# A change to a kernel

A Trainium2 kernel in Tile for eight cores. Each change is traced through the code before it is run; then its result is given, and at the end why.

## The inputs

From the reference program:

~~~python
kernel_name = 'mk_adaln_d1_jaxref_r4_376f7b'
~~~

The reference program's inputs, by name, type and shape, before any split over the cores:

~~~text
L0_attn_x: bfloat16 [1, 2048, 512]
L0_attn_Q_w: bfloat16 [16, 512, 128]
L0_attn_Q_b: bfloat16 [16, 128]
L0_attn_K_w: bfloat16 [16, 512, 128]
L0_attn_K_b: bfloat16 [16, 128]
L0_attn_V_w: bfloat16 [16, 512, 128]
L0_attn_V_b: bfloat16 [16, 128]
L0_attn_O_w: bfloat16 [16, 128, 512]
L0_attn_O_b: bfloat16 [512]
L0_ffn_Wr: bfloat16 [512, 64]
L0_ffn_router_bias: bfloat16 [64]
L0_ffn_Wg: bfloat16 [64, 512, 128]
L0_ffn_Wu: bfloat16 [64, 512, 128]
L0_ffn_Wd: bfloat16 [64, 128, 512]
L0_ffn_Sg: bfloat16 [2, 512, 512]
L0_ffn_Su: bfloat16 [2, 512, 512]
L0_ffn_Sd: bfloat16 [2, 512, 512]
L0_c: bfloat16 [1, 512]
L0_wmod: bfloat16 [512, 3072]
~~~

## The kernel

This version passes the check below.

~~~python
import math
import concourse.bass as bass
from concourse import mybir
from concourse.libnrt import PhysicalAddress
from concourse.replica_groups import get_dma_mask_from_physical, logical_to_physical_core_id
BF = mybir.dt.bfloat16
FH = mybir.dt.float16
F32 = mybir.dt.float32
I32 = mybir.dt.int32
I16 = mybir.dt.int16
AF = mybir.ActivationFunctionType
ALU = mybir.AluOpType
AX = mybir.AxisListType
G8 = [list(range(8))]
ALL = ("core_a", "core_b", "hbm")
def input_shard_spec():
    s = {}
    for n in ("Q", "K", "V"):
        s[f"L0_attn_{n}_w"] = (ALL, None, None)
        s[f"L0_attn_{n}_b"] = (ALL, None)
    for n in ("Wg", "Wu", "Wd"):
        s[f"L0_ffn_{n}"] = (ALL, None, None)
    return s
def kernel(tc, ins, outs):
    nc = tc.nc
    pid = nc.sync.partition_id()
    with tc.sbuf_pool(name="fl", bufs=1) as flp:
        flag = flp.tile([1, 1], I32, name="flag")
        body(tc, ins, outs, pid, flag, False)
        v = nc.values_load(flag[0:1, 0:1], min_val=0, max_val=1)
        with tc.If(v > 0):
            body(tc, ins, outs, pid, flag, True)
def body(tc, ins, outs, pid, flag, slow):
    nc = tc.nc
    V, S, P, T = nc.vector, nc.scalar, nc.gpsimd, nc.tensor
    out = outs[0]
    g = lambda n: ins["L0_" + n]
    x = g("attn_x")
    d_all = nc.dram_tensor("d_alls" if slow else "d_all", [2048, 512], FH)
    d_snd = nc.dram_tensor("d_snds" if slow else "d_snd", [2048, 512], BF)
    SC = 1.0 / math.sqrt(128.0)
    with tc.sbuf_pool(name="c", bufs=1) as c, tc.sbuf_pool(name="w", bufs=1 if slow else 2) as w, \
         tc.sbuf_pool(name="rg", bufs=1) as rg, tc.sbuf_pool(name="fw", bufs=3) as fw, tc.sbuf_pool(name="pp", bufs=1 if slow else 4) as pp, \
         tc.psum_pool(name="psS", bufs=3) as psS, tc.psum_pool(name="psO", bufs=2) as psO, tc.psum_pool(name="psM", bufs=3) as psM:
        def mm(shape=(128, 512), dt=F32):
            return psM.tile(list(shape), dt, name="mm", tag="mm")
        cT = c.tile([128, 4], BF, name="cT")
        nc.scalar.dma_start(out=cT[:], in_=g("c")[0].rearrange("(p k) -> p k", k=4))
        xc = [rg.tile([128, 4, 512], BF, name=f"xc{j}", offset=24576 + 4096 * j) for j in range(4)]
        xv = x[0].rearrange("(j t p) d -> j p t d", p=128, t=4)
        nc.sync.dma_start(out=xc[0][:, 0:2], in_=xv[0][:, 0:2])
        nc.sync.dma_start(out=xc[0][:, 2:4], in_=xv[0][:, 2:4])
        wm = [rg.tile([128, 4, 1024], BF, name="wma", offset=0), rg.tile([128, 4, 2048], BF, name="wmb", offset=8192)]
        wmv = g("wmod").rearrange("(p k) n -> p k n", k=4)
        nc.sync.dma_start(out=wm[0][:], in_=wmv[:, :, 0:1024])
        wq = rg.tile([128, 2, 4, 128], BF, name="wq", offset=82176)
        wk = rg.tile([128, 2, 4, 128], BF, name="wk", offset=84224)
        wv = rg.tile([128, 2, 4, 128], BF, name="wv", offset=86272)
        for wt, n in ((wq, "Q"), (wk, "K"), (wv, "V")):
            nc.sync.dma_start(out=wt[:], in_=g(f"attn_{n}_w").rearrange("h (p k) d -> p h k d", k=4))
        nc.sync.dma_start(out=xc[1][:], in_=xv[1])
        bc = c.tile([128, 3, 2], BF, name="bc")
        with nc.allow_non_contiguous_dma(reason="small"):
            for i, n in enumerate("QKV"):
                nc.scalar.dma_start(out=bc[:, i, :], in_=g(f"attn_{n}_b").rearrange("h d -> d h"))
        for j in range(2, 4):
            nc.sync.dma_start(out=xc[j][:], in_=xv[j])
        nc.sync.dma_start(out=wm[1][:], in_=wmv[:, :, 1024:3072])
        hs = c.tile([128, 2, 4, 256], BF, name="hs")
        xo = hs[:, 0].rearrange("p (a c) b -> p a (c b)", a=2)
        for j in range(4):
            nc.sync.dma_start(out=xo[(j % 2) * 64:(j % 2) * 64 + 64, j // 2, :],
                              in_=x[0][bass.ds(pid * 64 + 512 * j, 64), :])
        obc = c.tile([128, 4], BF, name="obc")
        nc.sync.dma_start(out=obc[:], in_=g("attn_O_b").rearrange("(p k) -> p k", k=4))
        rbb = c.tile([128, 64], BF, name="rbb")
        nc.sync.dma_start(out=rbb[:], in_=g("ffn_router_bias")[:].unsqueeze(0).to_broadcast([128, 64]))
        wr = c.tile([128, 4, 64], BF, name="wr")
        nc.sync.dma_start(out=wr[:], in_=g("ffn_Wr").rearrange("(p k) e -> p k e", k=4))
        ow = c.tile([128, 16, 512], BF, name="ow")
        nc.sync.dma_start(out=ow[:], in_=g("attn_O_w").rearrange("h d m -> d h m"))
        if not slow:
            zt = c.tile([128, 512], BF, name="zt")
            P.memset(zt[:], 0.0)
            nc.sync.dma_start(out=d_snd[:, :].rearrange("(t p) d -> p t d", p=128), in_=zt[:].unsqueeze(1).to_broadcast([128, 16, 512]))
        ident = c.tile([128, 128], BF, name="ident")
        ones = c.tile([128, 128], BF, name="ones")
        V.memset(ones[:], 1.0)
        identh = c.tile([128, 128], FH, name="identh")
        P.affine_select(out=ident[:], in_=ones[:], pattern=[[1, 128]], compare_op=ALU.is_equal, fill=0.0, base=0, channel_multiplier=-1)
        V.tensor_copy(identh[:], ident[:])
        T1 = c.tile([128, 128], BF, name="T1")
        P.affine_select(out=T1[:], in_=ones[:], pattern=[[1, 128]], compare_op=ALU.is_ge, fill=0.0, base=0, channel_multiplier=-1)
        P.memset(T1[0:64, 64:128], 0.0)
        T2 = c.tile([128, 128], BF, name="T2")
        P.memset(T2[:], 0.0)
        P.memset(T2[0:64, 0:64], 1.0)
        P.memset(T2[64:128, 64:128], 1.0)
        T3 = c.tile([128, 128], BF, name="T3")
        P.memset(T3[:], 0.0)
        P.memset(T3[0:64, 64:128], 1.0)
        i16_ = c.tile([128, 16], I32, name="i16_")
        P.iota(i16_[:], pattern=[[1, 16]], base=0, channel_multiplier=0)
        io64 = c.tile([128, 64], F32, name="io64")
        P.iota(io64[:], pattern=[[1, 64]], base=0, channel_multiplier=0, allow_small_or_imprecise_dtypes=True)
        iop = c.tile([128, 1], F32, name="iop")
        P.iota(iop[:], pattern=[[0, 1]], base=0, channel_multiplier=1, allow_small_or_imprecise_dtypes=True)
        if slow:
            io2k = c.tile([128, 2048], I16, name="io2k")
            P.iota(io2k[:], pattern=[[1, 2048]], base=0, channel_multiplier=0, allow_small_or_imprecise_dtypes=True)
        hib = c.tile([128, 2, 64], BF, name="hib")
        P.iota(hib[:].rearrange("p a (r e) -> p a r e", e=8), pattern=[[8, 2], [1, 8], [0, 8]], base=0, channel_multiplier=0, allow_small_or_imprecise_dtypes=True)
        I16_8 = c.tile([128, 16, 8], I16, name="I16_8")
        P.iota(I16_8[:], pattern=[[8, 16], [0, 8]], base=0, channel_multiplier=0)
        I8_64 = c.tile([128, 8, 64], I16, name="I8_64")
        P.iota(I8_64[:], pattern=[[1, 8], [0, 64]], base=0, channel_multiplier=0)
        pm = c.tile([128, 1], I32, name="pm")
        P.iota(pm[:], pattern=[[0, 1]], base=0, channel_multiplier=1)
        pm8 = c.tile([128, 1], I32, name="pm8")
        V.tensor_scalar(out=pm8[:], in0=pm[:], scalar1=7, scalar2=None, op0=ALU.bitwise_and)
        pd8 = c.tile([128, 1], I32, name="pd8")
        V.tensor_scalar(out=pd8[:], in0=pm[:], scalar1=3, scalar2=None, op0=ALU.arith_shift_right)
        Em = c.tile([128, 8, 128], BF, name="Em")
        P.memset(Em[:], 0.0)
        with nc.allow_low_precision(reason="zeros and ones"):
            for s2 in range(8):
                V.tensor_tensor(out=Em[:, s2, :].rearrange("p (a b) -> p a b", b=8)[:, :, s2], in0=i16_[:], in1=pd8[:].to_broadcast([128, 16]), op=ALU.is_equal)
        mk2 = c.tile([128, 8], F32, name="mk2")
        V.tensor_tensor(out=mk2[:], in0=i16_[:, 0:8], in1=pm8[:].to_broadcast([128, 8]), op=ALU.is_equal)
        mk1 = c.tile([128, 8], F32, name="mk1")
        V.tensor_copy(mk1[:], mk2[:])
        TT = c.tile([128, 2, 128], BF, name="TT")
        P.affine_select(out=TT[:, 0, :], in_=ones[:], pattern=[[1, 128]], compare_op=ALU.is_ge, fill=0.0, base=-1, channel_multiplier=-1)
        P.affine_select(out=TT[:, 1, :], in_=ones[:], pattern=[[1, 128]], compare_op=ALU.is_ge, fill=0.0, base=0, channel_multiplier=-1)
        nhalf = c.tile([128, 4], F32, name="nhalf")
        P.memset(nhalf[:], -0.5)
        none_ = c.tile([128, 1], F32, name="none_")
        P.memset(none_[:], -1.0)
        th = w.tile([128, 4], F32, name="th")
        S.activation(th[:], cT[:], AF.Tanh, scale=0.5)
        cs = c.tile([128, 4], F32, name="cs")
        V.tensor_scalar(out=cs[:], in0=th[:], scalar1=0.5, scalar2=0.5, op0=ALU.mult, op1=ALU.add)
        V.tensor_tensor(out=cs[:], in0=cs[:], in1=cT[:], op=ALU.mult)
        csh = c.tile([128, 4, 2], BF, name="csh")
        V.tensor_copy(csh[:, :, 0], cs[:])
        V.tensor_tensor(out=csh[:, :, 1], in0=cs[:], in1=csh[:, :, 0], op=ALU.subtract)
        def st4(ap):
            return ap.rearrange("q (p k) -> q p k", k=4)
        def modcol(vec, add1, name):
            r = c.tile([128, 4], F32, name=name)
            ps = mm((128, 4, 2))
            for dc in range(4):
                for k in range(4):
                    T.matmul(ps[:, dc, :], lhsT=st4(wm[vec > 1][:, k, vec % 2 * 512 if vec < 2 else vec * 512 - 1024:][:, 0:512])[:, :, dc],
                             rhs=csh[:, k, :], start=(k == 0), stop=(k == 3))
            t0 = w.tile([128, 4], F32, name="mct")
            V.tensor_scalar(out=t0[:], in0=ps[:, :, 0], scalar1=add1, scalar2=None, op0=ALU.add)
            V.tensor_tensor(out=r[:], in0=t0[:], in1=ps[:, :, 1], op=ALU.add)
            return r
        sa = modcol(0, 0.0, "sa")
        ca = modcol(1, 1.0, "ca")
        hT = rg.tile([128, 4, 2048], FH, name="hT", offset=40960)
        qT = rg.tile([128, 2, 2048], FH, name="qT", offset=57344)
        kT = rg.tile([128, 2, 2048], FH, name="kT", offset=65536)
        va = rg.tile([128, 16, 2, 130], FH, name="va", offset=73728)
        P.memset(va[:, :, :, 128:130], 1.0)
        bcf = c.tile([128, 3, 2], F32, name="bcf")
        qbf, kbf, vbf = bcf[:, 0], bcf[:, 1], bcf[:, 2]
        ri_all = c.tile([128, 32], F32, name="ri_all")
        def rstd_of(mv, n):
            ve = w.tile([128, 4], F32, name="ve")
            P.tensor_scalar(out=ve[:, 0:n], in0=mv[:, 0:n, 1], scalar1=1e-5, scalar2=None, op0=ALU.add)
            rs = w.tile([128, 4], F32, name="rs")
            P.tensor_tensor(out=rs[:, 0:n], in0=ve[:, 0:n], in1=nhalf[:, 0:n], op=ALU.pow)
            return rs
        def affine(dst, src, sc, bi, act):
            if act:
                S.activation(dst, src, AF.Identity, scale=sc, bias=bi)
            elif sc is None:
                V.tensor_scalar(out=dst, in0=src, scalar1=bi, scalar2=None, op0=ALU.add)
            else:
                V.tensor_scalar(out=dst, in0=src, scalar1=sc, scalar2=bi, op0=ALU.mult, op1=ALU.add)
        def ln1(j):
            st = w.tile([128, 4, 6], F32, name="st")
            mv = w.tile([128, 4, 2], F32, name="mv")
            for t in range(4):
                V.bn_stats(st[:, t, :], xc[j][:, t, :])
                V.bn_aggr(mv[:, t, :], st[:, t, :])
            if j == 0:
                rs2 = [rstd_of(mv[:, 0:2, :], 2), rstd_of(mv[:, 2:4, :], 2)]
                rs = [rs2[t // 2][:, t % 2:t % 2 + 1] for t in range(4)]
            else:
                rs4 = rstd_of(mv, 4)
                rs = [rs4[:, t:t + 1] for t in range(4)]
            xh = rg.tile([128, 4, 512], FH, name=f"xh{j}", offset=88320 + 4096 * (j % 2))
            for t in range(4):
                V.tensor_scalar(out=xh[:, t, :], in0=xc[j][:, t, :], scalar1=mv[:, t, 0:1], scalar2=rs[t],
                                op0=ALU.subtract, op1=ALU.mult)
            return xh
        def stage1(j, xh):
            js = slice(j * 512, j * 512 + 512)
            def tr(k):
                ps = mm((128, 512), FH)
                for t in range(4):
                    T.transpose(ps[:, t * 128:t * 128 + 128], st4(xh[:, t, :])[:, :, k], identh[:])
                affine(hT[:, k, js], ps[:], ca[:, k:k + 1], sa[:, k:k + 1], k % 2 == 0 if j < 3 else False)
            def qk(h, wt, bf, dst, act):
                ps = mm()
                for k in range(4):
                    T.matmul(ps[:], lhsT=wt[:, h, k, :], rhs=hT[:, k, js], start=(k == 0), stop=(k == 3))
                if act:
                    S.activation(dst[:, h, js], ps[:], AF.Identity, bias=bf[:, h:h + 1])
                else:
                    affine(dst[:, h, js], ps[:], None, bf[:, h:h + 1], False)
            def vu(t2):
                ps = mm()
                for t in (2 * t2, 2 * t2 + 1):
                    for k in range(4):
                        T.matmul(ps[:, (t % 2) * 256:(t % 2) * 256 + 256], lhsT=hT[:, k, j * 512 + t * 128: j * 512 + t * 128 + 128],
                                 rhs=wv[:, :, k, :], start=(k == 0), stop=(k == 3))
                dst = va[:, 4 * j + 2 * t2:4 * j + 2 * t2 + 2, :, 0:128]
                src = ps[:].rearrange("p (t h d) -> p t h d", t=2, h=2)
                if t2 == 0 and j < 2:
                    S.copy(dst, src)
                else:
                    V.tensor_copy(dst, src)
            u = [lambda k=k: tr(k) for k in range(4)]
            u += [lambda: qk(0, wq, qbf, qT, j < 2), lambda: qk(0, wk, kbf, kT, False), lambda: vu(0), lambda: vu(1),
                  lambda: qk(1, wq, qbf, qT, j < 2), lambda: qk(1, wk, kbf, kT, False)]
            return u
        snd = [c.tile([128, 8, 2, 2, 64], FH, name=f"snd{a}") for a in range(2)]
        def attn_out(j, h, On):
            ps = mm((128, 512), FH)
            for b in range(4):
                T.transpose(ps[:, b * 128:b * 128 + 128], On[b // 2][:, b % 2, :], identh[:])
            affine(snd[j // 2][:, :, h, j % 2, :], ps[:].rearrange("p (r i) -> p r i", r=8), None, vbf[:, h:h + 1], False)
        def evac_O(j, h, O, bb, On):
            c0 = (j * 2 + h) * 4 + 2 * bb
            V.reciprocal(ri_all[:, c0:c0 + 2], O[:, :, 128])
            for b in range(2):
                if b == 0:
                    S.activation(On[:, b, :], O[:, b, 0:128], AF.Copy, scale=ri_all[:, c0 + b:c0 + b + 1])
                else:
                    V.tensor_scalar(out=On[:, b, :], in0=O[:, b, 0:128], scalar1=ri_all[:, c0 + b:c0 + b + 1], scalar2=None, op0=ALU.mult)
        def attn(j, h):
            groups = [[(4 * j, 0, 0)], [(4 * j + 1, 128, 0), (4 * j + 3, 384, 384)], [(4 * j + 2, 256, 0)]]
            groups += [[(kb, 0, 0)] for kb in range(4 * j)]
            last = {b: len(groups) - 1 for b in range(2)}
            st = {"O": None, "seen": set()}
            def score(gr):
                tot = gr[-1][2] + 512 - gr[-1][1]
                Sp = psS.tile([128, 512], F32, name="Sp", tag="Sp")
                for kb, qs, off in gr:
                    T.matmul(Sp[:, off:off + 512 - qs], lhsT=kT[:, h, kb * 128:kb * 128 + 128],
                             rhs=qT[:, h, j * 512 + qs:j * 512 + 512], start=True, stop=True)
                Pt = pp.tile([128, 512], FH, name="Pt")
                S.activation(Pt[:, 0:tot], Sp[:, 0:tot], AF.Exp, scale=SC, bias=none_[:])
                for kb, qs, off in gr:
                    if kb >= 4 * j:
                        P.affine_select(out=Pt[:, off:off + 128], in_=Pt[:, off:off + 128], pattern=[[1, 128]],
                                        compare_op=ALU.is_ge, fill=0.0, base=0, channel_multiplier=-1)
                return Pt
            def value(gi, gr, Pt):
                if st["O"] is None:
                    st["O"] = [psO.tile([128, 2, 130], F32, name="O", tag="O") for _ in range(2)]
                O = st["O"]
                for kb, qs, off in gr:
                    for b in range(qs // 128, 4):
                        bb = b // 2
                        T.matmul(O[bb][:, b % 2, 0:129], lhsT=Pt[:, off + b * 128 - qs:off + b * 128 - qs + 128],
                                 rhs=va[:, kb, h, 0:129], start=bb not in st["seen"], stop=(gi == len(groups) - 1),
                                 skip_group_check=True)
                        st["seen"].add(bb)
            def fin_():
                On = [w.tile([128, 2, 128], FH, name=f"On{bb}", tag="On", bufs=4) for bb in range(2)]
                for bb in range(2):
                    evac_O(j, h, st["O"][bb], bb, On[bb])
                return On
            return groups, score, value, fin_
        def attn_all(j, fill):
            seq = []
            for h in range(2):
                groups, score, value, fin_ = attn(j, h)
                for gi, gr in enumerate(groups):
                    seq.append((h, gi, gr, score, value, fin_, gi == len(groups) - 1))
            AHEAD = 3
            Pts = {}
            pend = []
            nf = 0
            for i in range(len(seq) + AHEAD):
                if i < len(seq):
                    h, gi, gr, score, value, fin_, lst = seq[i]
                    Pts[i] = score(gr)
                if i >= AHEAD:
                    h, gi, gr, score, value, fin_, lst = seq[i - AHEAD]
                    value(gi, gr, Pts.pop(i - AHEAD))
                    if pend and i - AHEAD >= pend[0][2] + 3:
                        h0, On, _ = pend.pop(0)
                        attn_out(j, h0, On)
                    if lst:
                        pend.append((h, fin_(), i - AHEAD))
                want = (i + 1) * len(fill) // len(seq)
                while nf < min(want, len(fill)):
                    fill[nf]()
                    nf += 1
            for h0, On, _ in pend:
                attn_out(j, h0, On)
        def attn_slow(j, h):
            On = [w.tile([128, 2, 128], FH, name=f"On{bb}", tag="On", bufs=4) for bb in range(2)]
            for b in range(4):
                n = (4 * j + b + 1) * 128
                q0 = j * 512 + b * 128
                Ss = rg.tile([128, 2048], F32, name=f"Ss{j}{h}{b}", offset=88320)
                for o in range(0, n, 512):
                    m = min(512, n - o)
                    Sp = psS.tile([128, 512], F32, name="Sp", tag="Sp")
                    T.matmul(Sp[:, 0:m], lhsT=qT[:, h, q0:q0 + 128], rhs=kT[:, h, o:o + m], start=True, stop=True)
                    V.tensor_scalar(out=Ss[:, o:o + m], in0=Sp[:, 0:m], scalar1=SC, scalar2=None, op0=ALU.mult)
                P.affine_select(out=Ss[:, n - 128:n], in_=Ss[:, n - 128:n], pattern=[[-1, 128]], compare_op=ALU.is_ge,
                                fill=-100000.0, base=0, channel_multiplier=1)
                mx = w.tile([128, 1], F32, name="mx")
                V.tensor_reduce(out=mx[:], in_=Ss[:, 0:n], axis=AX.X, op=ALU.max)
                V.tensor_scalar(out=mx[:], in0=mx[:], scalar1=-1.0, scalar2=None, op0=ALU.mult)
                Pq = pp.tile([128, 2048], FH, name="Pq")
                S.activation(Pq[:, 0:n], Ss[:, 0:n], AF.Exp, bias=mx[:])
                O = psO.tile([128, 2, 130], F32, name="O", tag="O")
                for kb in range(n // 128):
                    ps = mm((128, 512), FH)
                    T.transpose(ps[:, 0:128], Pq[:, kb * 128:kb * 128 + 128], identh[:])
                    pT = w.tile([128, 128], FH, name="pT")
                    V.tensor_copy(pT[:], ps[:, 0:128])
                    T.matmul(O[:, 0, 0:129], lhsT=pT[:], rhs=va[:, kb, h, 0:129], start=(kb == 0), stop=(kb == n // 128 - 1))
                V.reciprocal(ri_all[:, b:b + 1], O[:, 0, 128:129])
                V.tensor_scalar(out=On[b // 2][:, b % 2, :], in0=O[:, 0, 0:128], scalar1=ri_all[:, b:b + 1], scalar2=None, op0=ALU.mult)
            attn_out(j, h, On)
        rows = c.tile([128, 5, 512], F32, name="rows")
        ga, gb, cbB, sbB = (rows[:, i, :] for i in range(4))
        rowd = nc.dram_tensor("rowds" if slow else "rowd", [5, 512], F32)
        def modrows():
            mc = c.tile([128, 5, 4], F32, name="mc")
            for i, vec in ((0, 2), (1, 5)):
                r = modcol(vec, 0.0, f"g{vec}")
                m1 = w.tile([128, 4], F32, name="m1")
                V.scalar_tensor_tensor(out=m1[:], in0=r[:], scalar=-1.0, in1=r[:], op0=ALU.mult, op1=ALU.max)
                V.tensor_scalar(out=m1[:], in0=m1[:], scalar1=0.25, scalar2=None, op0=ALU.max)
                m2 = w.tile([128, 4], F32, name="m2")
                V.tensor_scalar(out=m2[:], in0=r[:], scalar1=0.0, scalar2=2.0, op0=ALU.is_ge, op1=ALU.mult)
                V.scalar_tensor_tensor(out=mc[:, i, :], in0=m2[:], scalar=-1.0, in1=m1[:], op0=ALU.add, op1=ALU.mult)
            V.tensor_copy(mc[:, 2, :], modcol(4, 1.0, "cb")[:])
            V.tensor_copy(mc[:, 3, :], modcol(3, 0.0, "sb")[:])
            V.tensor_tensor(out=mc[:, 4, :], in0=mc[:, 0, :], in1=obc[:], op=ALU.mult)
            nc.sync.dma_start(out=rowd[:, :].rearrange("v (p k) -> p v k", k=4), in_=mc[:])
            nc.sync.dma_start(out=rows[:].rearrange("p v d -> p (v d)"), in_=rowd[:, :].flatten().unsqueeze(0).to_broadcast([128, 2560]))
        owf = ow[:].bitcast(FH)
        sdf, edf = [None], [None]
        def fold_o():
            for r in range(16):
                (V if r % 2 else P).tensor_tensor(out=owf[:, r, :], in0=ow[:, r, :], in1=ga, op=ALU.mult)
        def fold_s():
            sdf[0] = sd[:].bitcast(FH)
            for s_ in range(2):
                for hc in range(4):
                    V.tensor_tensor(out=sdf[0][:, s_, hc, :], in0=sd[:, s_, hc, :], in1=gb, op=ALU.mult)
        def fold_e():
            edf[0] = ed[:].bitcast(FH)
            for e in range(8):
                V.tensor_tensor(out=edf[0][:, e, :], in0=ed[:, e, :], in1=gb, op=ALU.mult)
        def xb_prep():
            for a in range(2):
                P.tensor_tensor(out=xb[:, a, :], in0=rows[:, 4, :], in1=xo[:, a, :], op=ALU.add)
            V.tensor_copy(rb[:], rbb[:])
        rc = [c.tile([128, 8, 2, 2, 64], FH, name=f"rc{a}") for a in range(2)]
        xb = c.tile([128, 2, 512], F32, name="xb")
        x2 = [c.tile([128, 512], F32, name=f"x2_{a}") for a in range(2)]
        n2 = [c.tile([128, 512], FH, name=f"n2_{a}") for a in range(2)]
        h2T = c.tile([128, 4, 256], FH, name="h2T")
        GS = [c.tile([128, 8, 8], F32, name=f"GS{a}") for a in range(2)]
        GR = [c.tile([128, 8, 8], F32, name=f"GR{a}") for a in range(2)]
        rb = c.tile([128, 64], F32, name="rb")
        lg = [c.tile([128, 68], F32, name=f"lg{a}") for a in range(2)]
        for a in range(2):
            P.memset(lg[a][:, 64:68], 1e30)
        rc8 = [c.tile([128, 8], BF, name=f"rc8_{a}") for a in range(2)]
        def exch(o, i, shared, pat, kind):
            with tc.collective(replica_groups=G8, shared_outs=[shared], sems=1) as cc:
                (r,) = cc.sems
                cc.remote_dma_broadcast_einops(o, i, remote_sem=r, **{kind: pat})
                cc.wait_inc(r, 16, acquire=[shared])
        def a2a(a):
            exch(rc[a][:].rearrange("p r h j i -> p r (h j i)"), snd[a][:].rearrange("p r h j i -> p r (h j i)"),
                 rc[a][:], "R p S f -> S p R f", "rearrange")
        def owner(a, mid=None):
            ps = mm()
            for r in range(8):
                for h in range(2):
                    T.matmul(ps[:], lhsT=rc[a][:, r, h].rearrange("p j i -> p (j i)"), rhs=(owf if a else ow)[:, 2 * r + h, :],
                             start=(r == 0 and h == 0), stop=(r == 7 and h == 1))
            if a:
                V.tensor_tensor(out=x2[a][:], in0=ps[:], in1=xb[:, a, :], op=ALU.add)
            else:
                V.tensor_tensor(out=x2[a][:], in0=ps[:], in1=ga, op=ALU.mult)
                V.tensor_tensor(out=x2[a][:], in0=x2[a][:], in1=xb[:, a, :], op=ALU.add)
            st = w.tile([128, 1, 6], F32, name="st2")
            mv = w.tile([128, 1, 2], F32, name="mv2")
            V.bn_stats(st[:, 0, :], x2[a][:])
            V.bn_aggr(mv[:, 0, :], st[:, 0, :])
            rs = rstd_of(mv, 1)
            t1 = fw.tile([128, 512], F32, name="t1", tag="f512")
            V.scalar_tensor_tensor(out=t1[:], in0=x2[a][:], scalar=mv[:, 0, 0:1], in1=cbB, op0=ALU.subtract, op1=ALU.mult)
            h2f = fw.tile([128, 512], F32, name="h2f", tag="f512")
            V.scalar_tensor_tensor(out=h2f[:], in0=t1[:], scalar=rs[:, 0:1], in1=sbB, op0=ALU.mult, op1=ALU.add)
            S.copy(n2[a][:], h2f[:])
            hl = w.tile([128, 512], FH, name="hl")
            V.tensor_tensor(out=hl[:], in0=h2f[:], in1=n2[a][:], op=ALU.subtract)
            if mid:
                mid()
            pth = mm((128, 512), FH)
            ptl = mm((128, 512), FH)
            for src, pt in ((n2[a], pth), (hl, ptl)):
                for k in range(4):
                    T.transpose(pt[:, k * 128:k * 128 + 128], st4(src[:])[:, :, k], identh[:])
            hh = h2T[:, :, a * 128:a * 128 + 128]
            S.copy(hh, pth[:].rearrange("p (k t) -> p k t", k=4))
            hl2 = w.tile([128, 4, 128], FH, name="hl2")
            V.tensor_copy(hl2[:], ptl[:].rearrange("p (k t) -> p k t", k=4))
            lp = mm((128, 64))
            for k in range(4):
                T.matmul(lp[:], lhsT=hh[:, k, :], rhs=wr[:, k, :], start=(k == 0), stop=False)
            for k in range(4):
                T.matmul(lp[:], lhsT=hl2[:, k, :], rhs=wr[:, k, :], start=False, stop=(k == 3))
            V.tensor_tensor(out=lg[a][:, 0:64], in0=lp[:], in1=rb[:], op=ALU.add)
            m8 = w.tile([128, 8], F32, name="m8")
            V.max(m8[:], lg[a][:, 0:64])
            m8b = w.tile([128, 8], F32, name="m8b")
            P.memset(m8b[:, 4:8], 1e30)
            V.tensor_copy(m8b[:, 0:4], m8[:, 0:4])
            rp = w.tile([128, 68], F32, name="rp")
            V.match_replace(rp[:], m8b[:], lg[a][:], -3e38)
            mk = w.tile([128, 64], F32, name="mk")
            V.tensor_scalar(out=mk[:], in0=rp[:, 0:64], scalar1=-3e38, scalar2=None, op0=ALU.is_equal)
            if not slow:
                with nc.allow_low_precision(reason="counts up to 4"):
                    V.tensor_reduce(out=rc8[a][:], in_=mk[:].rearrange("p (c e) -> p c e", e=8), axis=AX.X, op=ALU.add)
            nm = w.tile([128, 1], F32, name="nm")
            V.tensor_scalar(out=nm[:], in0=m8[:, 0:1], scalar1=-1.0, scalar2=None, op0=ALU.mult)
            ee = w.tile([128, 64], F32, name="ee")
            S.activation(ee[:], lg[a][:, 0:64], AF.Exp, bias=nm[:])
            e4 = w.tile([128, 4], F32, name="e4")
            den = w.tile([128, 1], F32, name="den")
            S.activation(e4[:], m8[:, 0:4], AF.Exp, bias=nm[:], accum_out=den[:])
            rd = w.tile([128, 1], F32, name="rd")
            V.reciprocal(rd[:], den[:])
            V.tensor_scalar(out=ee[:], in0=ee[:], scalar1=rd[:], scalar2=1e-30, op0=ALU.mult, op1=ALU.max)
            V.tensor_tensor(out=GS[a][:].rearrange("p r e -> p (r e)"), in0=ee[:], in1=mk[:], op=ALU.mult)
            dv = d_all[a * 1024:(a + 1) * 1024, :].rearrange("(r p) d -> p r d", p=128)
            with tc.collective(replica_groups=G8, shared_outs=[GR[a][:], d_all[a * 1024:(a + 1) * 1024, :]], sems=2) as cc:
                cc.remote_dma_broadcast_einops(GR[a][:], GS[a][:], remote_sem=cc.sems[0], rearrange="R p S e -> S p R e")
                cc.remote_dma_broadcast_einops(dv, n2[a][:], remote_sem=cc.sems[1], repeat="R p d -> S p R d")
                cc.wait_inc(cc.sems[0], 16, acquire=[GR[a][:]])
                cc.wait_inc(cc.sems[1], 16, acquire=[d_all[a * 1024:(a + 1) * 1024, :]])
        ps_s = {}
        A_ = [rg.tile([128, 8, 128], BF, name=f"A{a}", offset=82176 + 2048 * a) for a in range(2)]
        B_ = [rg.tile([128, 4, 8, 64], BF, name=f"B{a}", offset=86272 + 4096 * a) for a in range(2)]
        Ms = [c.tile([128, 8], BF, name=f"Ms{a}") for a in range(2)]
        def tables(a):
            M = w.tile([128, 8, 8], BF, name="M")
            V.tensor_scalar(out=M[:], in0=GR[a][:], scalar1=0.0, scalar2=None, op0=ALU.is_gt)
            pp_ = mm((128, 8, 8))
            T.matmul(pp_[:], lhsT=T1[:], rhs=M[:], start=True, stop=False)
            for r in range(8):
                T.matmul(pp_[:], lhsT=T3[:], rhs=M[:, r:r + 1, :].to_broadcast([128, 8, 8]), start=False, stop=(a == 0 and r == 7))
                if r < 7:
                    T.matmul(pp_[:, r + 1:8, :], lhsT=T2[:], rhs=M[:, r:r + 1, :].to_broadcast([128, 7 - r, 8]), start=False, stop=False)
            if a == 0:
                with nc.allow_low_precision(reason="small counts"):
                    V.tensor_reduce(out=Ms[0][:], in_=M[:].rearrange("p r e -> p e r"), axis=AX.X, op=ALU.add)
            else:
                T.matmul(pp_[:], lhsT=ones[:], rhs=Ms[0][:].unsqueeze(1).to_broadcast([128, 8, 8]), start=False, stop=True)
            pq_ = mm((128, 8, 8))
            for e in range(8):
                T.matmul(pq_[:], lhsT=TT[:, 0, :], rhs=M[:, :, e:e + 1].to_broadcast([128, 8, 8]), start=(e == 0), stop=(e == 7))
                if e < 7:
                    T.matmul(pq_[:, :, e + 1:8], lhsT=ident[:], rhs=M[:, :, e:e + 1].to_broadcast([128, 8, 7 - e]), start=False, stop=False)
            sf = w.tile([128, 64], F32, name="sf")
            V.tensor_tensor(out=sf[:].rearrange("p (r e) -> p r e", e=8), in0=pp_[:], in1=M[:], op=ALU.mult)
            pq = w.tile([128, 64], BF, name="pq")
            S.copy(pq[:].rearrange("p (r e) -> p r e", e=8), pq_[:])
            si = w.tile([128, 64], I16, name="si")
            V.tensor_scalar(out=si[:], in0=sf[:], scalar1=-1.0, scalar2=None, op0=ALU.add)
            lo = w.tile([128, 64], I16, name="lo")
            V.tensor_scalar(out=lo[:], in0=si[:], scalar1=7, scalar2=None, op0=ALU.bitwise_and)
            hi = w.tile([128, 64], I16, name="hi")
            V.tensor_tensor(out=hi[:], in0=si[:], in1=lo[:], op=ALU.subtract)
            gr = w.tile([128, 64], BF, name="gr")
            P.tensor_copy(gr[:], GR[a][:].rearrange("p r e -> p (r e)"))
            Bt = w.tile([128, 8, 64], BF, name="Bt")
            V.tensor_tensor(out=Bt[:], in0=lo[:].unsqueeze(1).to_broadcast([128, 8, 64]), in1=I8_64[:], op=ALU.is_equal)
            S.activation(B_[a][:, 1].rearrange("p s e -> p (s e)"), Bt[:].rearrange("p s e -> p (s e)"), AF.Copy, scale=iop[:])
            V.tensor_tensor(out=A_[a][:].rearrange("p r (s e) -> p r s e", e=8),
                            in0=hi[:].rearrange("p (r e) -> p r e", e=8).unsqueeze(2).to_broadcast([128, 8, 16, 8]),
                            in1=I16_8[:].unsqueeze(1).to_broadcast([128, 8, 16, 8]), op=ALU.is_equal)
            for v, t_ in ((0, hib[:, a, :]), (2, gr[:]), (3, pq[:])):
                V.tensor_tensor(out=B_[a][:, v], in0=Bt[:], in1=t_.unsqueeze(1).to_broadcast([128, 8, 64]), op=ALU.mult)
        X_ = []
        def xpart(a):
            if a == 0:
                X_.append(psS.tile([128, 4, 8, 8], F32, name="X", tag="Sp"))
            for r in range(8):
                T.matmul(X_[0][:], lhsT=A_[a][:, r, :], rhs=B_[a][:, :, :, r * 8:r * 8 + 8], start=(a == 0 and r == 0), stop=(a == 1 and r == 7))
        def xtable():
            Xm = w.tile([128, 4, 8, 8], BF, name="Xm")
            V.tensor_tensor(out=Xm[:], in0=X_[0][:], in1=mk1[:].unsqueeze(1).unsqueeze(1).to_broadcast([128, 4, 8, 8]), op=ALU.mult)
            Y = mm((128, 4, 8))
            for s2 in range(8):
                T.matmul(Y[:], lhsT=Em[:, s2, :], rhs=Xm[:, :, s2, :], start=(s2 == 0), stop=(s2 == 7))
            Z = c.tile([128, 4, 8], F32, name="Z")
            V.tensor_copy(Z[:], Y[:])
            rid = c.tile([128, 8], F32, name="rid")
            idx = c.tile([128, 8], I32, name="idx")
            V.scalar_tensor_tensor(out=idx[:], in0=Z[:, 0], scalar=128.0, in1=Z[:, 1], op0=ALU.mult, op1=ALU.add)
            if slow:
                V.tensor_copy(rid[:], idx[:])
            dst = c.tile([128, 8], I32, name="dst")
            if not slow:
                em_ = w.tile([128, 8], F32, name="em_")
                V.tensor_scalar(out=em_[:], in0=Z[:, 2], scalar1=0.0, scalar2=4096.0, op0=ALU.is_le, op1=ALU.mult)
                V.tensor_tensor(out=em_[:], in0=em_[:], in1=Z[:, 3], op=ALU.add)
                V.scalar_tensor_tensor(out=dst[:], in0=Z[:, 0], scalar=128.0, in1=em_[:], op0=ALU.mult, op1=ALU.add)
            return Z, rid, idx, dst
        tot = c.tile([128, 2, 8], F32, name="tot")
        Dm = [c.tile([128, 8, 128], BF, name=f"Dm{a}") for a in range(2)] if not slow else None
        def totals():
            for a in range(2):
                ps = mm((128, 8))
                T.matmul(ps[:], lhsT=ones[:], rhs=rc8[a][:], start=True, stop=True)
                V.tensor_copy(tot[:, a, :], ps[:])
        def dmat(a):
            for c2 in range(4):
                ps = mm((128, 2, 2, 128))
                for ci in range(2):
                    T.matmul(ps[:, ci].rearrange("p u t -> p (u t)"), lhsT=rc8[a][:, 2 * c2 + ci:2 * c2 + ci + 1].to_broadcast([128, 128]),
                             rhs=TT[:].rearrange("p u t -> p (u t)"), start=True, stop=True)
                se = w.tile([128, 2, 2, 128], FH, name="se")
                S.copy(se[:], ps[:])
                le = w.tile([128, 2, 128], FH, name="le")
                V.tensor_scalar(out=le[:], in0=se[:, :, 0, :], scalar1=iop[:], scalar2=None, op0=ALU.is_le)
                V.scalar_tensor_tensor(out=Dm[a][:, 2 * c2:2 * c2 + 2, :], in0=se[:, :, 1, :], scalar=iop[:], in1=le[:], op0=ALU.is_gt, op1=ALU.mult)
        def late_loads():
            for t_, n in ((sg, "Sg"), (su, "Su"), (sd, "Sd")):
                nc.sync.dma_start(out=t_[:], in_=g("ffn_" + n).rearrange("s (p k) h -> p s k h", k=4) if n != "Sd" else g("ffn_Sd").rearrange("s (k p) h -> p s k h", p=128))
            nc.sync.dma_start(out=eg[:], in_=g("ffn_Wg").rearrange("e (p k) h -> p e k h", k=4))
            nc.sync.dma_start(out=eu[:], in_=g("ffn_Wu").rearrange("e (p k) h -> p e k h", k=4))
            nc.sync.dma_start(out=ed[:], in_=g("ffn_Wd").rearrange("e p d -> p e d"))
        xh_ = ln1(0)
        P.tensor_copy(bcf[:], bc[:])
        for u in stage1(0, xh_):
            u()
        for j in range(4):
            fill = []
            if j < 3:
                xh_ = ln1(j + 1)
                fill = stage1(j + 1, xh_)
            if j == 1:
                fill += [modrows, xb_prep]
            if j == 3:
                sg = rg.tile([128, 2, 4, 512], BF, name="sg", offset=0)
                su = rg.tile([128, 2, 4, 512], BF, name="su", offset=8192)
                sd = rg.tile([128, 2, 4, 512], BF, name="sd", offset=16384)
                eg = rg.tile([128, 8, 4, 128], BF, name="eg", offset=24576)
                eu = rg.tile([128, 8, 4, 128], BF, name="eu", offset=32768)
                ed = rg.tile([128, 8, 512], BF, name="ed", offset=40960)
                late_loads()
                a2a(0)
                fill = [lambda: owner(0)] + [lambda: None] * 2 + [fold_o] + [lambda: None] + [fold_s]
            if slow:
                if j < 3:
                    for u in fill:
                        u()
                for h in range(2):
                    attn_slow(j, h)
                if j == 3:
                    for u in fill:
                        u()
            else:
                attn_all(j, fill)
        def silu_mul(gp, up, dst, n):
            tt = w.tile([128, 256], F32, name="tt")
            S.activation(tt[:, 0:n], gp, AF.Tanh, scale=0.5)
            t2 = w.tile([128, 256], F32, name="t2")
            V.scalar_tensor_tensor(out=t2[:, 0:n], in0=tt[:, 0:n], scalar=1.0, in1=gp, op0=ALU.add, op1=ALU.mult)
            V.scalar_tensor_tensor(out=dst, in0=t2[:, 0:n], scalar=0.5, in1=up, op0=ALU.mult, op1=ALU.mult)
        fin = xb
        def sh_up(a, s):
            for h2 in range(2):
                ps = mm((128, 2, 2, 128))
                for i, wt in ((0, sg), (1, su)):
                    for hi_ in range(2):
                        hc = 2 * h2 + hi_
                        for k in range(4):
                            T.matmul(ps[:, i, hi_, :], lhsT=wt[:, s, k, hc * 128:hc * 128 + 128], rhs=h2T[:, k, a * 128:a * 128 + 128],
                                     start=(k == 0), stop=(k == 3))
                silu_mul(ps[:, 0].rearrange("p c t -> p (c t)"), ps[:, 1].rearrange("p c t -> p (c t)"),
                         hs2[a][:, s, 2 * h2:2 * h2 + 2, :].rearrange("p c t -> p (c t)"), 256)
        def sh_down(a):
            ps = mm()
            for s in range(2):
                for hc in range(4):
                    T.matmul(ps[:], lhsT=hs2[a][:, s, hc, :], rhs=sdf[0][:, s, hc, :], start=(s == 0 and hc == 0), stop=(s == 1 and hc == 3))
            return ps
        def fin_add(a, ps):
            V.tensor_tensor(out=fin[:, a, :], in0=ps[:], in1=x2[a][:], op=ALU.add)
        hs2 = [c.tile([128, 2, 4, 128], BF, name=f"hs2_{a}") for a in range(2)]
        xgs = [None] * 8
        def gather(e):
            xgs[e] = w.tile([128, 512], FH, name="xg", bufs=1) if slow else rg.tile([128, 512], FH, name=f"xg{e}", offset=73728 + 1024 * e)
            P.indirect_dma_start(out=xgs[e][:], out_offset=None, in_=d_all[:], in_offset=bass.IndirectOffsetOnAxis(ap=idx[:, e:e + 1], axis=0))
        fold_e()
        a2a(1)
        tables(0)
        sh_up(0, 0)
        d0 = []
        def mid():
            sh_up(0, 1)
            d0.append(sh_down(0))
        owner(1, mid)
        xpart(0)
        fin_add(0, d0[0])
        sh_up(1, 0)
        tables(1)
        xpart(1)
        Z, rid, idx, dst = xtable()
        if not slow:
            for e in range(8):
                gather(e)
            totals()
        sh_up(1, 1)
        fin_add(1, sh_down(1))
        if not slow:
            ok = w.tile([128, 32], F32, name="ok")
            V.tensor_scalar(out=ok[:], in0=ri_all[:], scalar1=1.0 / 60000, scalar2=None, op0=ALU.is_ge)
            V.scalar_tensor_tensor(out=ok[:], in0=ri_all[:], scalar=1000.0, in1=ok[:], op0=ALU.is_le, op1=ALU.mult)
            okm = c.tile([128, 1], F32, name="okm")
            V.tensor_reduce(out=okm[:], in_=ok[:], axis=AX.X, op=ALU.min)
            okt = w.tile([128, 1], F32, name="okt")
            V.tensor_reduce(out=okt[:], in_=tot[:].rearrange("p a c -> p (a c)"), axis=AX.X, op=ALU.max)
            V.tensor_scalar(out=okt[:], in0=okt[:], scalar1=128.5, scalar2=None, op0=ALU.is_le)
            V.tensor_tensor(out=okm[:], in0=okm[:], in1=okt[:], op=ALU.mult)
            oka = c.tile([128, 8, 1], F32, name="oka")
        def set_flag():
            okb = c.tile([128, 1], BF, name="okb")
            with nc.allow_low_precision(reason="zeros and ones"):
                V.tensor_reduce(out=okb[:], in_=oka[:].rearrange("p r d -> p (r d)"), axis=AX.X, op=ALU.min)
            fps = mm((128, 1))
            T.matmul(fps[0:1, 0:1], lhsT=okb[:], rhs=ones[:, 0:1], start=True, stop=True)
            V.tensor_scalar(out=flag[:], in0=fps[0:1, 0:1], scalar1=127.5, scalar2=None, op0=ALU.is_lt)
        yy = c.tile([128, 8, 512], BF, name="yy") if slow else rg.tile([128, 8, 512], BF, name="yy", offset=65536)
        if slow:
            DT = rg.tile([128, 8, 2048], BF, name="DT", offset=49152)
        prev = []
        xts, hes = {}, {}
        def ex_load(e):
            pt = mm((128, 512), FH)
            for k in range(4):
                T.transpose(pt[:, k * 128:k * 128 + 128], st4(xgs[e][:])[:, :, k], identh[:])
            xts[e] = w.tile([128, 4, 128], FH, name="xt", bufs=1 if slow else 4)
            if e % 2:
                V.tensor_copy(xts[e][:], pt[:].rearrange("p (k t) -> p k t", k=4))
            else:
                S.copy(xts[e][:], pt[:].rearrange("p (k t) -> p k t", k=4))
        def ex_gu(es):
            gu = psS.tile([128, 2, 2, 128], F32, name="gu", tag="Sp")
            for q, e in enumerate(es):
                for i, wt in ((0, eg), (1, eu)):
                    for k in range(4):
                        T.matmul(gu[:, i, q, :], lhsT=wt[:, e, k, :], rhs=xts[e][:, k, :], start=(k == 0), stop=(k == 3))
            he = w.tile([128, 2, 128], BF, name="he")
            n = len(es) * 128
            silu_mul(gu[:, 0].rearrange("p q t -> p (q t)")[:, 0:n], gu[:, 1].rearrange("p q t -> p (q t)")[:, 0:n],
                     he[:].rearrange("p q t -> p (q t)")[:, 0:n], n)
            for q, e in enumerate(es):
                hes[e] = he[:, q, :]
        def ex_y(e):
            yp = psO.tile([128, 512], F32, name="yp", tag="O")
            T.matmul(yp[:], lhsT=hes[e], rhs=edf[0][:, e, :], start=True, stop=True)
            if e % 2:
                V.tensor_scalar(out=yy[:, e, :], in0=yp[:], scalar1=Z[:, 2, e:e + 1], scalar2=None, op0=ALU.mult)
            else:
                S.activation(yy[:, e, :], yp[:], AF.Identity, scale=Z[:, 2, e:e + 1])
            if not slow:
                i_ = P.indirect_dma_start(out=d_snd[:], out_offset=bass.IndirectOffsetOnAxis(ap=dst[:, e:e + 1], axis=0), in_=yy[:, e, :],
                                          in_offset=None, bounds_check=2047, oob_is_err=False).ins
                for p_ in prev:
                    tc.declare_no_dep(i_, p_, reason="rows of different experts are distinct")
                prev.append(i_)
        if slow:
            for e in range(8):
                gather(e)
                V.tensor_scalar(out=DT[:, e, :], in0=io2k[:], scalar1=rid[:, e:e + 1], scalar2=None, op0=ALU.is_equal)
                ex_load(e)
                ex_gu([e])
                ex_y(e)
        else:
            for e in range(4):
                ex_load(e)
            ex_gu([0, 1])
            for p2 in range(4):
                if p2 < 3:
                    ex_gu([2 * p2 + 2, 2 * p2 + 3])
                ex_y(2 * p2)
                ex_y(2 * p2 + 1)
                if p2 < 2:
                    ex_load(2 * p2 + 4)
                    ex_load(2 * p2 + 5)
            dmat(0)
            dmat(1)
        og = [rg.tile([128, 512], BF, name=f"og{a}", offset=16384 + 1024 * a) for a in range(2)]
        ev = [rg.tile([128, 8, 512] if slow else [128, 2, 8, 256], BF, name=f"ev{a}", offset=8192 * a) for a in range(2)]
        ov = out[0].rearrange("(j r i) d -> j i r d", j=4, r=8)
        if slow:
            part = [rg.tile([128, 8, 512], BF, name=f"part{a}", offset=24576 + 8192 * a) for a in range(2)]
            red = [c.tile([128, 512], BF, name=f"red{a}") for a in range(2)]
        else:
            rcv = [rg.tile([128, 8, 512], BF, name=f"rcv{a}", offset=49152 + 8192 * a) for a in range(2)]
            Q4 = [(a, q) for a in range(2) for q in range(2)]
            with tc.collective(replica_groups=G8, shared_outs=[rcv[0][:], rcv[1][:], oka[:]], sems=5) as cc:
                for i, (a, q) in enumerate(Q4):
                    cc.remote_dma_broadcast_einops(rcv[a][:, :, q * 256:q * 256 + 256], d_snd[a * 1024:(a + 1) * 1024, q * 256:q * 256 + 256],
                                                   remote_sem=cc.sems[i], rearrange="R (S q) d -> S q R d")
                cc.remote_dma_broadcast_einops(oka[:], okm[:], remote_sem=cc.sems[4], repeat="R p d -> S p R d")
                for i, (a, q) in enumerate(Q4):
                    cc.wait_inc(cc.sems[i], 16, acquire=[rcv[a][:, :, q * 256:q * 256 + 256]])
                cc.wait_inc(cc.sems[4], 16, acquire=[oka[:]])
            for a, q in Q4:
                ps = mm((128, 256))
                for r in range(8):
                    T.matmul(ps[:], lhsT=Dm[a][:, r, :], rhs=rcv[a][:, r, q * 256:q * 256 + 256], start=(r == 0), stop=(r == 7))
                V.tensor_tensor(out=og[a][:, q * 256:q * 256 + 256], in0=ps[:], in1=fin[:, a, q * 256:q * 256 + 256], op=ALU.add)
            set_flag()
            for a in range(2):
                P.memset(ev[a][:], 0.0)
            with tc.collective(replica_groups=G8, shared_outs=[ev[0][:], ev[1][:]], sems=4) as cc:
                for arm in tc.SwitchCoreId([mybir.EngineType.Pool]):
                    r = arm.logical % 8
                    first = arm.logical - r
                    to = logical_to_physical_core_id(first, arm.node_id_4)
                    pa = PhysicalAddress.from_phys(to, node_id=arm.node_id_4)
                    if r:
                        mask = get_dma_mask_from_physical(int(arm) % 128, to)
                        for i, (a, q) in enumerate(Q4):
                            cc.remote_dma(ev[a][:, q, r, :], og[a][:, q * 256:q * 256 + 256], remote_sem=cc.sems[i],
                                          pid=pa.pnc, routing_id=pa.rid, dma_engine_mask=mask)
                    else:
                        cc.wait_entry_barrier(synchronizes=[ev[0][:], ev[1][:]])
                        n = sum(bin(get_dma_mask_from_physical(logical_to_physical_core_id(first + k, arm.node_id_4), to)).count("1")
                                for k in range(1, 8))
                        for i, (a, q) in enumerate(Q4):
                            cc.wait_inc(cc.sems[i], n, acquire=[ev[a][:, q]])
            for a, q in Q4:
                for jj in range(2):
                    js = slice(jj * 64, jj * 64 + 64)
                    nc.sync.dma_start(out=ov[2 * a + jj][:, 0, q * 256:q * 256 + 256], in_=og[a][js, q * 256:q * 256 + 256])
                    nc.sync.dma_start(out=ov[2 * a + jj][:, 1:8, q * 256:q * 256 + 256], in_=ev[a][js, q, 1:8, :])
        for a in range(2 if slow else 0):
            for r in range(8):
                ps = mm()
                for e in range(8):
                    T.matmul(ps[:], lhsT=DT[:, e, a * 1024 + r * 128:a * 1024 + r * 128 + 128], rhs=yy[:, e, :], start=(e == 0), stop=(e == 7))
                V.tensor_copy(part[a][:, r, :], ps[:])
            with tc.collective(replica_groups=G8, shared_outs=[red[a][:]], shared_ins=[part[a][:]], sems=1) as cc:
                (rr,) = cc.sems
                cc.remote_dma_broadcast_einops(red[a][:], part[a][:], remote_sem=rr, reduce="R p S d -> S p d", op=ALU.add)
                cc.wait_inc(rr, 64, acquire=[red[a][:]], acquire_for_writing=[part[a][:]])
            V.tensor_tensor(out=og[a][:], in0=red[a][:], in1=fin[:, a, :], op=ALU.add)
            exch(ev[a][:], og[a][:], ev[a][:], "R p d -> S p R d", "repeat")
            for jj in range(2):
                nc.sync.dma_start(out=ov[2 * a + jj], in_=ev[a][jj * 64:jj * 64 + 64, :, :])
~~~

## The check

Each version is built for the chip and then run in the instruction-level simulator with its race detector on. The run must end, and the outputs must be finite and agree with the reference within bounds. A version can fail by a data race, a semaphore race, a deadlock, NaN or inf, wrong values, a read of memory that it has not written, or a refusal by the build. The simulator fills memory that was never written with NaN and refuses most reads of bytes that still belong to an earlier tile. Tile gives a tile its slot at its first write; tiles of one tag take their slots in the order in which the code first writes them, while other ready work may be reordered; a deadlock over slots is found when the kernel is built. The race detector takes semaphore waits and drains, with what follows from them, as order. Queue order serves between TensorE's matmuls and transposes, except in the row-tile case below; on another engine it does not order a compute instruction's write after an earlier compute instruction's read, whatever the distance. It also counts as data races, when nothing orders them, two engines on one PSUM bank and 32-partition quadrant, reads included; two matmuls from different row tiles of one tiling mode into one bank and quadrant; and two Pool instructions in which different Q7 cores both read or both write the same 16 partitions, the cores being counted from each operand's start partition. A wait on an engine's compute instruction covers its earlier compute instructions. Most reads of SBUF or PSUM bytes last written under another tensor's name are refused, padding included.

## Change 1, to the kernel above

~~~diff
--- before.py
+++ after.py
@@ -736,8 +736,6 @@
                     T.matmul(ps[:], lhsT=Dm[a][:, r, :], rhs=rcv[a][:, r, q * 256:q * 256 + 256], start=(r == 0), stop=(r == 7))
                 V.tensor_tensor(out=og[a][:, q * 256:q * 256 + 256], in0=ps[:], in1=fin[:, a, q * 256:q * 256 + 256], op=ALU.add)
             set_flag()
-            for a in range(2):
-                P.memset(ev[a][:], 0.0)
             with tc.collective(replica_groups=G8, shared_outs=[ev[0][:], ev[1][:]], sems=4) as cc:
                 for arm in tc.SwitchCoreId([mybir.EngineType.Pool]):
                     r = arm.logical % 8
~~~

### Trace

1. The diff has one hunk. It deletes `for a in range(2): P.memset(ev[a][:], 0.0)` in the fast path, between `set_flag()` and the last collective. It touches `ev[0]` and `ev[1]`, each `[128, 2, 8, 256]` BF, 8192 bytes per partition, in pool `rg` at offsets 0 and 8192. No semaphore, PSUM bank, tag or index changes.

2. Who wrote these bytes before? `sg` lies at offset 0 and `su` at 8192, each `[128, 2, 4, 512]` BF, which is 2*4*512*2 = 8192 bytes. Both are loaded by `late_loads()`, a DMA on the sync queue, and read by `sh_up`. Before that, `wma` held 0..8191 and `wmb` 8192..24575. When the last collective is reached, the last local writes to 0..16383 carry the names `sg` and `su`.

3. Who writes `ev` now? The only remaining fast-path writer is `cc.remote_dma(ev[a][:, q, r, :], og[a][...], ...)` under `if r:`. The destination is `to`, computed from `first = arm.logical - r`.
   - Logical core 0: r = 0, it sends nothing, and it waits for the senders.
   - Core 1: writes `ev[a][:, q, 1, :]` on core 0 for the four (a, q).
   - Core 4: writes slice 4 on core 0.
   - Core 7: writes slice 7 on core 0.

   Core 0 therefore gets slices 1..7 of both q and both a. Slice 0 has no writer. No remote write targets cores 1..7.

4. Is the unwritten slice 0 on core 0 read? The output lines read `ev[a][js, q, 1:8, :]`, which leaves slice 0 out, and row group 0 comes from `og[a][js, ...]`. On core 0 the read slices have 64-partition halves js = 0..63 and 64..127, both covered by the 128-partition remote writes. `cc.wait_inc(cc.sems[i], n, acquire=[ev[a][:, q]])` with n summed over k = 1..7 stands before them. That suspicion closes for core 0.

5. Are the output DMAs restricted to core 0? The loop `for a, q in Q4: for jj in range(2):` stands outside `for arm in tc.SwitchCoreId(...)` and outside the collective block. Its lines `nc.sync.dma_start(out=ov[2 * a + jj][:, 1:8, q * 256:...], in_=ev[a][js, q, 1:8, :])` run on every core. Run for core 3 with a = 0, q = 0, jj = 0: the source is partitions 0..63, bytes 512..4095 of the region at offset 0. On core 3 no instruction wrote those bytes as `ev[0]`; they hold `sg` weights. For a = 1, q = 1 the source is bytes 8192+4096+512 .. 16383, which hold `su`. The deleted memset was the only write of them under `ev`'s name on cores 1..7.

6. Could the collective itself count as a write there? `shared_outs=[ev[0][:], ev[1][:]]` declares where remote data may land and gives the slot its dependencies. It moves no byte to cores 1..7, and the `acquire` appears only in the r = 0 arm. Nothing printed fills the bytes. Under the check's rule, most reads of bytes last written under another tensor's name are refused.

7. Does the removal open a race earlier? On core 0 the remote writes land over `sg` and `su`, whose last readers are the matmuls of `sh_up(1, 1)`. The matmul results feed `hs2`, `sh_down(1)`, `fin_add(1, ...)` and then `og`, all before the sends on the same core. For the receiver, `cc.wait_entry_barrier(synchronizes=[ev[0][:], ev[1][:]])` names these tensors as what the entry barrier covers, and the shared_outs slot depends on the release of the old tiles. The internals of the barrier are not printed, so no race is established. The indirect stores on Pool do not use `ev`.

8. Would the values be fine if the read were allowed? The bytes in `sg` and `su` are finite weights, so cores 1..7 would write finite junk into their row groups instead of zeros. Whether the comparison looks at those cores' outputs is not shown, but the read comes before any comparison.

9. Weighing: the read on cores 1..7 of `ev[a][js, q, 1:8, :]` has no writer under that name on any schedule, so it is certain. The possible race of step 7 is unproven. The forecast is a refused read of bytes that still belong to `sg` and `su`, at the first output DMA from `ev` on a core other than the first.

Verdict before the run: it reads memory that it has not written, or goes out of bounds (chance of passing: 5 in 100).

### Result

The version read memory that it had not written, or went out of bounds.

~~~text
concourse.bass_interp.WorkerFailure: Worker process crashed during simulation: 2 (exit code 1), 3 (exit code 1), 4 (exit code 1), 5 (exit code 1), 6 (exit code 1), 7 (exit code 1), 8 (exit code 1)
Worker 2 raised RuntimeError: Attempt to read data for sbuf tensor ev0_2371 (id: 339) accessed memory that's potentially conflicting with
- sg_1216 (line 566, id: 175)
(The other workers' errors are in this exception's `raised`, and on stderr.)
~~~

## Why change 1 failed

Another version passed the same check. Against the failing version:

~~~diff
--- before.py
+++ after.py
@@ -714,7 +714,10 @@
             dmat(0)
             dmat(1)
         og = [rg.tile([128, 512], BF, name=f"og{a}", offset=16384 + 1024 * a) for a in range(2)]
-        ev = [rg.tile([128, 8, 512] if slow else [128, 2, 8, 256], BF, name=f"ev{a}", offset=8192 * a) for a in range(2)]
+        if slow:
+            ev = [rg.tile([128, 8, 512], BF, name=f"ev{a}", offset=8192 * a) for a in range(2)]
+        else:
+            ev = [t_[:].rearrange("p s k h -> p (s k h)").rearrange("p (q r d) -> p q r d", q=2, r=8) for t_ in (sg, su)]
         ov = out[0].rearrange("(j r i) d -> j i r d", j=4, r=8)
         if slow:
             part = [rg.tile([128, 8, 512], BF, name=f"part{a}", offset=24576 + 8192 * a) for a in range(2)]
@@ -736,7 +739,7 @@
                     T.matmul(ps[:], lhsT=Dm[a][:, r, :], rhs=rcv[a][:, r, q * 256:q * 256 + 256], start=(r == 0), stop=(r == 7))
                 V.tensor_tensor(out=og[a][:, q * 256:q * 256 + 256], in0=ps[:], in1=fin[:, a, q * 256:q * 256 + 256], op=ALU.add)
             set_flag()
-            with tc.collective(replica_groups=G8, shared_outs=[ev[0][:], ev[1][:]], sems=4) as cc:
+            with tc.collective(replica_groups=G8, shared_outs=ev, sems=4) as cc:
                 for arm in tc.SwitchCoreId([mybir.EngineType.Pool]):
                     r = arm.logical % 8
                     first = arm.logical - r
@@ -748,7 +751,7 @@
                             cc.remote_dma(ev[a][:, q, r, :], og[a][:, q * 256:q * 256 + 256], remote_sem=cc.sems[i],
                                           pid=pa.pnc, routing_id=pa.rid, dma_engine_mask=mask)
                     else:
-                        cc.wait_entry_barrier(synchronizes=[ev[0][:], ev[1][:]])
+                        cc.wait_entry_barrier(synchronizes=ev)
                         n = sum(bin(get_dma_mask_from_physical(logical_to_physical_core_id(first + k, arm.node_id_4), to)).count("1")
                                 for k in range(1, 8))
                         for i, (a, q) in enumerate(Q4):
~~~

The stores `nc.sync.dma_start(out=ov[2 * a + jj][:, 1:8, ...], in_=ev[a][js, q, 1:8, :])` stand outside the `tc.SwitchCoreId` arms, so all eight cores run them. The sends under `if r:` all target `first`, so only that core's `ev` receives data. On the other seven, `P.memset(ev[a][:], 0.0)` was the only write under the name `ev`; `shared_outs` writes nothing. With it gone, offset 0 still holds `sg`, filled by `late_loads()`. The message names exactly this pair, `ev0` against `sg`, and its seven crashed workers, 2 to 8, fit seven cores without a delivery. The deciding rule, that most reads of bytes last written under another tensor's name are refused, comes from the check and the message.

The repair's `else:` branch makes `ev` a view of `(sg, su)`. The name read is then the name written. It does not fill the bytes: the seven cores still store weights as their row groups 1 to 7. It satisfies the check rather than restoring the zeros; the pass shows the comparison accepts those cores' outputs.

On a chip (not run) the failing version would read the same finite weights inside allocated SBUF and store them, as the passing one does. Only the checker objects; the first core's read slices are delivered and awaited.

The trace in hindsight. The forecast was right. Step 5 decided it: the stores stand outside the core switch, and seven cores have no `ev` writer. Step 6 held, since `shared_outs` moves no bytes. The recount agrees: `[128, 2, 8, 256]` BF is 8192 bytes per partition, and slices 1 to 7 begin at byte 512 of each 4096-byte q half. 

Step 7 left the entry barrier open, its internals not being printed; this result does not settle that, though the passing version keeps the barrier over the same bytes. Step 8 left open whether the other cores' outputs are compared; the repair's pass shows that weights there are accepted.

To carry over. When an initialising memset of a collective's landing buffer is removed, list the cores that receive no data and check whether they still run the later reads, since `shared_outs` writes nothing under the new name.
